# A change to a kernel

A Trainium2 kernel in Tile for eight cores. Each change is traced through the code before it is run; then its result is given, and at the end why.

## The inputs

From the reference program:

~~~python
kernel_name = 'mk_sandwich_d1_jaxref_r8_aa481d'
_drawn_inputs = setup_float32
def setup_float32(seed: int=0):
    np.random.seed(seed)
    _w = jnp.asarray
    def _L0_attn_setup():
        import jax, jax.numpy as jnp
        import numpy as np
        B, N, C = (2, 256, 128)
        H = 16
        D = C // H
        key = jax.random.key(0)
        ks = jax.random.split(key, 5)
        s = 0.02
        return {'x': jax.random.normal(ks[0], (B, N, C), dtype=jnp.float32), 'qkv_w': jax.random.normal(ks[1], (C, 3 * C), dtype=jnp.float32) * s, 'qkv_b': jax.random.normal(ks[2], (3 * C,), dtype=jnp.float32) * s, 'proj_w': jax.random.normal(ks[3], (C, C), dtype=jnp.float32) * s, 'proj_b': jax.random.normal(ks[4], (C,), dtype=jnp.float32) * s}
    _L0_attn_in = _L0_attn_setup()
    def _L0_ffn_setup():
        import jax, jax.numpy as jnp
        import numpy as np
        D_IN, D_HID = (128, 512)
        def _ternary(key, shape):
            return jax.random.randint(key, shape, -1, 2).astype(jnp.float32)
        def _tlin(x, w, s):
            return jnp.einsum('bsi,oi->bso', x, w) * s
        key = jax.random.key(0)
        ks = jax.random.split(key, 12)
        inv = lambda fan: 1.0 / np.sqrt(fan).astype(np.float32)
        return {'x': jax.random.normal(ks[0], (4, 256, D_IN), dtype=jnp.float32), 'w1_w': _ternary(ks[1], (D_HID, D_IN)), 'w1_s': jax.random.uniform(ks[2], (D_HID,), dtype=jnp.float32) * inv(D_IN), 'w2_w': _ternary(ks[3], (D_HID, D_IN)), 'w2_s': jax.random.uniform(ks[4], (D_HID,), dtype=jnp.float32) * inv(D_IN), 'h1_w': _ternary(ks[5], (D_HID, D_HID)), 'h1_s': jax.random.uniform(ks[6], (D_HID,), dtype=jnp.float32) * inv(D_HID), 'h2_w': _ternary(ks[7], (D_HID, D_HID)), 'h2_s': jax.random.uniform(ks[8], (D_HID,), dtype=jnp.float32) * inv(D_HID), 'w3_w': _ternary(ks[9], (D_IN, D_HID)), 'w3_s': jax.random.uniform(ks[10], (D_IN,), dtype=jnp.float32) * inv(D_HID)}
    _L0_ffn_in = _L0_ffn_setup()
    _d = {'L0_attn_x': _L0_attn_in['x'], 'L0_attn_qkv_w': _L0_attn_in['qkv_w'], 'L0_attn_qkv_b': _L0_attn_in['qkv_b'], 'L0_attn_proj_w': _L0_attn_in['proj_w'], 'L0_attn_proj_b': _L0_attn_in['proj_b'], 'L0_ffn_w1_w': _L0_ffn_in['w1_w'], 'L0_ffn_w1_s': _L0_ffn_in['w1_s'], 'L0_ffn_w2_w': _L0_ffn_in['w2_w'], 'L0_ffn_w2_s': _L0_ffn_in['w2_s'], 'L0_ffn_h1_w': _L0_ffn_in['h1_w'], 'L0_ffn_h1_s': _L0_ffn_in['h1_s'], 'L0_ffn_h2_w': _L0_ffn_in['h2_w'], 'L0_ffn_h2_s': _L0_ffn_in['h2_s'], 'L0_ffn_w3_w': _L0_ffn_in['w3_w'], 'L0_ffn_w3_s': _L0_ffn_in['w3_s']}
    _x0 = _d['L0_attn_x']
    _d['L0_attn_x'] = jax.random.normal(jax.random.fold_in(jax.random.key(0), 1), (16, 512, 128), dtype=_x0.dtype)
    del _x0
    return _d
def setup_float32(seed=0):
    import zlib
    import numpy as np
    out = dict(_drawn_inputs(seed))
    spreads = {}
    factors = {}
    for name, (base, spread) in spreads.items():
        noise = np.random.default_rng([zlib.crc32(name.encode()), seed]).standard_normal(out[name].shape)
        drawn = base * np.exp(spread * noise) if base else spread * noise
        out[name] = jnp.asarray(drawn.astype(out[name].dtype))
    for name, factor in factors.items():
        out[name] = (out[name] * factor).astype(out[name].dtype)
    return out
def setup_inputs():
    return {k: jnp.asarray(v).astype(jnp.bfloat16) for k, v in setup_float32(0).items()}
~~~

## The kernel

This version passes the check below. Parts that the changes do not touch are left out, as marked.

~~~python
import numpy as np
import concourse.bass as bass
import concourse.tile as tile
from concourse import mybir
from concourse.libnrt import PhysicalAddress
from concourse.replica_groups import get_cc_xor_peer_info
from concourse.libnrt import get_dma_mask_from_physical, logical_to_physical_core_id
from concourse.masks import make_identity
F32 = mybir.dt.float32
BF = mybir.dt.bfloat16
I32 = mybir.dt.int32
AF = mybir.ActivationFunctionType
OP = mybir.AluOpType
ET = mybir.EngineType
AX = mybir.AxisListType
P = 128
C = 128
H = 16
D = 8
EPS = 1e-5
SCALE = float(D) ** -0.5
SAFE = 70.0
UNITS = ((0, 0, (0, 1)), (0, 1, (0, 1)), (1, 0, (0, 1)), (1, 1, (0,)), (1, 1, (1,)))
class Op:
    def __init__(self, eng, dur, fn, deps=(), prio=50, cols=0, need=None, frees=()):
        self.eng = eng if isinstance(eng, tuple) else (eng,)
        self.dur, self.fn, self.prio, self.need = dur, fn, prio, need
        self.cols, self.weight = cols if isinstance(cols, tuple) else (cols, cols)
        self.deps = [d for d in deps if d is not None]
        self.frees = list(frees)
        self.banks = ()
        self.table = None
class Planner:
    HOP = {"ACT": 230, "DVE": 130, "PE": 130, "POOL": 200}
    def __init__(self):
        self.ops = []
        self.last = None
    def add(self, *a, **k):
        op = Op(*a, **k)
        op.id = len(self.ops)
        self.ops.append(op)
        return op
    def plan(self, t0, prio):
        free = {"PE": t0, "ACT": t0, "DVE": t0, "POOL": t0}
        avail = [t0] * 8
        ticks = {}
        table = "exp"
        n = len(self.ops)
        end = [None] * n
        banks = [()] * n
        wait = [len(o.deps) for o in self.ops]
        users = [[] for _ in range(n)]
        for o in self.ops:
            for d in o.deps:
                users[d.id].append(o)
        pending = {}
        def admit(o):
            e = o.eng[0]
            hop = self.HOP[e]
            r = t0
            for d in o.deps:
                r = max(r, end[d.id] + (hop if d.eng != o.eng else 60 if e == "DVE" else 0))
            pending[o.id] = (r, o)
        for o in self.ops:
            if not wait[o.id]:
                admit(o)
        order = []
        while pending:
            tail = self.last is not None and end[self.last.id] is not None
            cand = {}
            got = {}
            for r, o in pending.values():
                start = r
                for e in o.eng:
                    if free[e] > start:
                        start = free[e]
                if o.need:
                    if o.need not in got:
                        got[o.need] = self.pick(o.need, avail, tail)
                    bk = got[o.need]
                    if bk is None:
                        continue
                    for b in bk:
                        if avail[b] + 130 > start:
                            start = avail[b] + 130
                cand.setdefault(o.eng[0], []).append((start, prio[o.id], o.id, o))
            pick = None
            for c in cand.values():
                first = min(c)[0]
                x = min((y for y in c if y[0] <= first + 120), key=lambda y: (y[1], y[0], y[2]))
                if x[1] >= 7:
                    span = (x[3].dur + x[3].cols * 0.7) * 0.6
                    soon = [y for y in c if y[1] < 7 and y[0] < x[0] + span]
                    if soon:
                        x = min(soon, key=lambda y: (y[1], y[0], y[2]))
# ... lines 96 to 127 left out
        return end, order, banks
    def run(self, t0, prio=None):
        end, order, banks = self.plan(t0, prio or [o.prio for o in self.ops])
        for o in order:
            o.banks = banks[o.id]
        for o in order:
            o.fn(*([o.banks] if o.need else []))
    @staticmethod
    def pick(need, avail, tail):
        if need == "pair2":
            ks = sorted((k for k in range(3) if avail[2 * k] is not None and avail[2 * k + 1] is not None),
                        key=lambda k: max(avail[2 * k], avail[2 * k + 1]))
            if len(ks) < 2:
                return None
            return (2 * ks[0], 2 * ks[0] + 1, 2 * ks[1], 2 * ks[1] + 1)
        kind, n = need
        pool = (6, 7) if kind == "m" and not tail else range(8)
        bs = sorted((b for b in pool if avail[b] is not None), key=lambda b: avail[b])
        if kind == "m" and tail and len(bs) < 4:
            return None
        return tuple(bs[:n]) if len(bs) >= n else None
def input_shard_spec():
    return {"L0_attn_x": (("core_a", "core_b", "hbm"), None, None)}
def kernel(tc, ins, outs):
# ... lines 152 to 154 left out
    import contextlib
    es = contextlib.ExitStack()
    with es:
        cst = es.enter_context(tc.sbuf_pool(name="cst", bufs=1))
        wk = es.enter_context(tc.sbuf_pool(name="wk", bufs=3))
        sm = es.enter_context(tc.sbuf_pool(name="sm", bufs=6))
        ptp = es.enter_context(tc.sbuf_pool(name="ptp", bufs=8))
        psum = es.enter_context(tc.psum_pool(name="psum", bufs=1))
        pair = [psum.tile([P, 2, 512], F32, name=f"pair{k}", offset=4096 * k) for k in range(3)]
        solo = [psum.tile([P, 512], F32, name=f"solo{k}", offset=2048 * k) for k in range(8)]
        def bank(b, shape=None, dt=F32):
            v = solo[b][:]
            if dt == BF:
                v = v.bitcast(BF)
            if shape is None:
                return v[:, 0:512]
            size = 1
            for d in shape:
                size *= d
            names = "abc"[:len(shape)]
            return v[:, 0:size].rearrange(f"p ({' '.join(names)}) -> p {' '.join(names)}", **dict(zip(names[1:], shape[1:])))
        es.enter_context(tc.manual_schedule(engines={ET.Activation, ET.PE, ET.DVE, ET.Pool}))
        x_sb = [cst.tile([P, 2, 2, C], BF, name=f"x{b}") for b in range(2)]
        wqkv = cst.tile([P, 384], BF, name="wqkv")
        brow0 = cst.tile([1, 384], BF, name="brow0")
        bvB = cst.tile([P, 128], BF, name="bvB")
        pbB = cst.tile([P, 128], BF, name="pbB")
        projw = cst.tile([P, 128], BF, name="projw")
        qkvb = ins["L0_attn_qkv_b"]
        nc.sync.dma_start(out=x_sb[0][:], in_=x_in[0, :, :].rearrange("(u p t) c -> p u t c", u=2, t=2))
        nc.scalar.dma_start(out=wqkv[:], in_=ins["L0_attn_qkv_w"][:, :])
        nc.sync.dma_start(out=brow0[:], in_=qkvb[:].unsqueeze(0))
        nc.sync.dma_start(out=x_sb[1][:], in_=x_in[1, :, :].rearrange("(u p t) c -> p u t c", u=2, t=2))
        nc.sync.dma_start(out=bvB[:], in_=qkvb[256:384].unsqueeze(0).broadcast_to([P, 128]))
        nc.sync.dma_start(out=pbB[:], in_=ins["L0_attn_proj_b"][:].unsqueeze(0).broadcast_to([P, 128]))
        wnat = {}
        snat = {}
        for nm, o, i in (("w1", 512, 128), ("w2", 512, 128), ("h1", 512, 512), ("h2", 512, 512), ("w3", 128, 512)):
            oc = o // P
            wnat[nm] = cst.tile([P, oc, i], BF, name=f"wn_{nm}")
            snat[nm] = cst.tile([P, oc], BF, name=f"sn_{nm}")
# ... lines 196 to 198 left out
                nc.sync.dma_start(out=projw[:], in_=ins["L0_attn_proj_w"][:, :])
        ident = cst.tile([P, P], BF, name="ident")
        make_identity(nc, ident[:])
        nhalf = cst.tile([P, 4], F32, name="nhalf")
        nc.gpsimd.memset(nhalf[:], -0.5)
        one1 = cst.tile([1, 1], BF, name="one1")
        nc.vector.memset(one1[:], 1.0)
        one_row = cst.tile([1, P], BF, name="one_row")
        nc.vector.memset(one_row[:], 1.0)
        warm = cst.tile([1, 1], F32, name="warm")
        nc.scalar.activation(warm[:], one1[:], AF.Exp)
        onec = cst.tile([P, 1], BF, name="onec")
        nc.vector.memset(onec[:], 1.0)
        wqk = cst.tile([P, 2, 4, P], BF, name="wqk")
        nc.vector.memset(wqk[:], 0.0)
        brow = cst.tile([1, 2, 4, P], BF, name="brow")
        nc.vector.memset(brow[:], 0.0)
        nc.vector.memset(brow[:, 1, :, :].rearrange("p j (i e) -> p (j i) e", i=4)[:, :, D:D + 1], 1.0)
        negmax = [cst.tile([P, 4, 512], BF, name=f"negmax{b}") for b in range(2)]
        vaug = [cst.tile([P, 4, H, 32], BF, name=f"vaug{b}") for b in range(2)]
        nc.gpsimd.memset(negmax[0][:].rearrange("p j q -> p (j q)").bitcast(F32), 0.0)
        nc.vector.memset(vaug[0][:].rearrange("p k h e -> p (k h e)").bitcast(F32), 0.0)
        nc.vector.memset(vaug[0][:, :, :, D:D + 1], 1.0)
        serial = [0]
        class Norm:
            def __init__(self, n):
                serial[0] += 1
                k = serial[0]
                self.n = n
                self.st = cst.tile([P, n, 6], F32, name=f"st{k}")
                self.mv = cst.tile([P, n, 2], F32, name=f"mv{k}")
                self.ve = cst.tile([P, n, 1], F32, name=f"ve{k}")
                self.r = cst.tile([P, n, 1], F32, name=f"rs{k}")
            def stats(self, srcs):
                for k, v in enumerate(srcs):
                    nc.vector.bn_stats(self.st[:, k, :], v)
                for k in range(self.n):
                    nc.vector.bn_aggr(self.mv[:, k, :], self.st[:, k, :])
            def rstd(self):
                nc.gpsimd.tensor_scalar(self.ve[:], self.mv[:, :, 1:2], EPS, None, op0=OP.add)
                nc.gpsimd.tensor_tensor(self.r[:], self.ve[:], nhalf[:, 0:self.n].unsqueeze(2), op=OP.pow)
            def mean(self, t):
                return self.mv[:, t, 0:1]
            def rs(self, t):
                return self.r[:, t, :]
        xn = [cst.tile([P, 4, C], BF, name=f"xn{b}") for b in range(2)]
        norm0 = [Norm(4), Norm(4)]
        def ln_stats(b):
            norm0[b].stats([x_sb[b][:, u, t, :] for u in range(2) for t in range(2)])
        def ln_apply(b):
            for k in range(4):
                nc.vector.tensor_scalar(xn[b][:, k, :], x_sb[b][:, k // 2, k % 2, :], norm0[b].mean(k), norm0[b].rs(k), op0=OP.subtract, op1=OP.mult)
        ln_stats(0)
        norm0[0].rstd()
        wsq = cst.tile([P, 256], BF, name="wsq")
        nc.scalar.activation(wsq[:], wqkv[:, 0:256], AF.Square)
        bsq = cst.tile([1, 256], BF, name="bsq")
        nc.scalar.activation(bsq[:], brow0[:, 0:256], AF.Square)
        for s in range(2):
            nc.scalar.copy(
                wqk[:, s, :, :].rearrange("p j (i e) -> p j i e", i=4)[:, :, :, 0:D],
                wqkv[:, s * 128:(s + 1) * 128].rearrange("p (j i e) -> p j i e", j=4, i=4),
            )
        for s in range(2):
            nc.scalar.copy(
                brow[:, s, :, :].rearrange("p j (i e) -> p j i e", i=4)[:, :, :, 0:D],
                brow0[:, s * 128:(s + 1) * 128].rearrange("p (j i e) -> p j i e", j=4, i=4),
            )
        cps = bank(6)[0:1, 0:256]
        nc.tensor.matmul(cps, lhsT=onec[:], rhs=wsq[:], start=True, stop=False)
        nc.tensor.matmul(cps, lhsT=one1[:], rhs=bsq[:], start=False, stop=True)
        hn = cst.tile([1, 32], F32, name="hn")
        nc.vector.tensor_reduce(hn[:], cps.rearrange("p (g e) -> p g e", e=D), axis=AX.X, op=OP.add)
        hp = cst.tile([1, 16], F32, name="hp")
        nc.vector.tensor_tensor(hp[:], hn[:, 0:16], hn[:, 16:32], op=OP.mult)
        hm = cst.tile([1, 1], F32, name="hm")
        nc.vector.reduce_max(hm[:], hp[:], axis=AX.X)
        flag = cst.tile([1, 1], I32, name="flag")
        limit = (SAFE / (129.0 * SCALE)) ** 2
        nc.vector.tensor_scalar(flag[:], hm[:], limit, None, op0=OP.is_gt)
        bcol = cst.tile([P, 8], F32, name="bcol")
        bps = bank(7)[:, 0:8]
        for s in range(2):
            for j in range(4):
                nc.tensor.matmul(bps[:, s * 4 + j:s * 4 + j + 1], lhsT=brow[:, s, j, :], rhs=one1[:], start=True, stop=True)
        unsafe = nc.values_load(flag[0:1, 0:1], engines=[ET.PE, ET.DVE], min_val=0, max_val=1)
        ln_apply(0)
        nc.vector.tensor_copy(bcol[:], bps)
        qT = [[cst.tile([P, 512], BF, name=f"qT{b}{j}") for j in range(4)] for b in range(2)]
        kT = [[cst.tile([P, 512], BF, name=f"kT{b}{j}") for j in range(4)] for b in range(2)]
        xnTs = [cst.tile([P, 512], BF, name=f"xnT{b}") for b in range(2)]
        def turn_x(b, bk):
            tp = bank(bk, dt=BF)
            for k in range(4):
                nc.tensor.transpose(tp[:, k * P:(k + 1) * P], xn[b][:, k, :], ident[:])
        def turn_x_evac(b, bk):
            nc.vector.tensor_copy(xnTs[b][:], bank(bk, dt=BF))
        def qk_mm(b, j, which, bk):
            nc.tensor.matmul(bank(bk), lhsT=wqk[:, which, j, :], rhs=xnTs[b][:], start=True, stop=True)
        def qk_evac(b, j, which, bk, act=False, slow=False):
            bias = bcol[:, which * 4 + j:which * 4 + j + 1]
            dst = (qT, kT)[which][b][j]
            if act:
                nc.scalar.activation(dst[:], bank(bk), AF.Identity, bias=bias)
            elif which == 0 and not slow:
                nc.vector.scalar_tensor_tensor(dst[:], bank(bk), bias, negmax[b][:, j, :], op0=OP.add, op1=OP.add)
            else:
                nc.vector.tensor_scalar(dst[:], bank(bk), bias, None, op0=OP.add)
        def v_mm(b, bk):
            for k in range(4):
                nc.tensor.matmul(bank(bk)[:, k * P:(k + 1) * P], lhsT=xnTs[b][:, k * P:(k + 1) * P], rhs=wqkv[:, 256:384], start=True, stop=True)
        def v_evac(b, bk):
            nc.vector.tensor_tensor(
                vaug[b][:, :, :, 0:D], bank(bk, (4, H, D)),
                bvB[:].rearrange("p (h e) -> p h e", e=D).unsqueeze(1).broadcast_to([P, 4, H, D]), op=OP.add)
        def row_max(b):
            with tc.If(unsafe):
                turn_x(b, 6)
                turn_x_evac(b, 6)
                for j in range(4):
                    for w in range(2):
                        qk_mm(b, j, w, 6 + w)
                        qk_evac(b, j, w, 6 + w, slow=True)
                mx = wk.tile([P, 4, 4, 4], F32, name="mx")
                for j in range(4):
                    for t in range(4):
                        for i in range(4):
                            ps = bank(6 + i % 2)
                            nc.tensor.matmul(ps, lhsT=qT[b][j][32 * i:32 * i + 32, t * P:(t + 1) * P],
                                             rhs=kT[b][j][32 * i:32 * i + 32, :], start=True, stop=True, tile_position=(32 * i, 0))
                            nc.vector.reduce_max(mx[:, t, j, i:i + 1], ps, axis=AX.X)
                for j in range(4):
                    mp = wk.tile([P, 4, P], BF, name="mp")
                    nc.vector.memset(mp[:], 0.0)
                    nc.vector.tensor_scalar(mp[:].rearrange("p t (i e) -> p t i e", i=4)[:, :, :, D], mx[:, :, j, :], -1.0, None, op0=OP.mult)
                    tp = bank(6 + j % 2, dt=BF)
                    for t in range(4):
                        nc.tensor.transpose(tp[:, t * P:(t + 1) * P], mp[:, t, :], ident[:])
                    nc.vector.tensor_copy(negmax[b][:, j, :], tp)
        wT = {}
        wS = {}
        for nm in wnat:
            oc, i = wnat[nm].shape[1], wnat[nm].shape[2]
            wS[nm] = (cst.tile([P, oc, i], BF, name=f"ws_{nm}"), cst.tile([P, oc], F32, name=f"sf_{nm}"))
            wT[nm] = cst.tile([P, i // P, oc, P], BF, name=f"wT_{nm}")
        def scale_weight(nm, a, lo, hi):
            ws, sf = wS[nm]
            if a == 0 and lo == 0:
                nc.gpsimd.tensor_scalar(sf[:], snat[nm][:], 0.5 if nm == "w2" else 1.0, None, op0=OP.mult)
            nc.gpsimd.tensor_scalar(ws[:, a, lo:hi], wnat[nm][:, a, lo:hi], sf[:, a:a + 1], None, op0=OP.mult)
        def turn_weight(nm, g, bk):
            ws = wS[nm][0]
            oc, i = ws.shape[1], ws.shape[2]
            ic = i // P
            for n, (k, a) in enumerate([(k, a) for k in range(ic) for a in range(oc)][g * 4:g * 4 + 4]):
                src = ws[:, a, :].rearrange("p (m c) -> p c m", c=ic)[:, k, :] if ic > 1 else ws[:, a, :]
                nc.tensor.transpose(bank(bk, dt=BF)[:, n * P:(n + 1) * P], src, ident[:])
        def turn_weight_evac(nm, g, bk):
            flat = wT[nm][:].rearrange("p k a o -> p (k a o)")
            nc.vector.tensor_copy(flat[:, g * 4 * P:(g + 1) * 4 * P], bank(bk, dt=BF))
        NU = len(UNITS)
        nq = [P * len(ts) for _, _, ts in UNITS]
# ... lines 361 to 367 left out
        pts = {}
        def scores(g, bks):
            u, j, ks = groups[g]
            b, qh, ts = UNITS[u]
            q0 = qh * 256 + ts[0] * P
            n = nq[u]
            for x, kt in enumerate(ks):
                for i in range(4):
                    nc.tensor.matmul(pair[bks[i] // 2][:, bks[i] % 2, :].rearrange("p (k q) -> p k q", q=n)[:, x, :], lhsT=kT[b][j][32 * i:32 * i + 32, kt * P:(kt + 1) * P],
                                     rhs=qT[b][j][32 * i:32 * i + 32, q0:q0 + n],
                                     start=True, stop=True, tile_position=(32 * i, 0))
        def expo(g, c, bks):
            u, j, ks = groups[g]
            pt = ptp.tile([P, 2, len(ks), nq[u]], BF, name="pt")
            nc.scalar.activation(pt[:].rearrange("p h k q -> p h (k q)"), pair[bks[2 * c] // 2][:], AF.Exp, scale=SCALE)
            pts[g, c] = pt
        def units(nm, shape, dt=BF):
            return [cst.tile([P] + shape(len(UNITS[u][2])), dt, name=f"{nm}{u}") for u in range(NU)]
# ... lines 386 to 404 left out
        def nt(u):
            return range(len(UNITS[u][2]))
        def av(u, j, gs, bk):
            b, qh, ts = UNITS[u]
            po = bank(bk, (len(ts), 4, D + 1))
            begin = True
            for g in gs:
                for i in range(4):
                    for x, kt in enumerate(groups[g][2]):
                        for t in nt(u):
                            nc.tensor.matmul(po[:, t, i, :], lhsT=pts[g, i // 2][:, i % 2, x, t * P:(t + 1) * P],
                                             rhs=vaug[b][:, kt, 4 * j + i, 0:D + 1],
                                             start=begin, stop=(kt == 3), skip_group_check=True)
                            begin = False
        def av_evac(u, j, bk):
            n = len(nt(u))
            po = bank(bk, (n, 4, D + 1))
            rc = rec[u][:, :, 4 * j:4 * j + 4, :]
            nc.vector.reciprocal(rc, po[:, :, :, D:D + 1])
            nc.vector.tensor_tensor(o_sb[u][:, :, 4 * j:4 * j + 4, :], po[:, :, :, 0:D], rc.broadcast_to([P, n, 4, D]), op=OP.mult)
        def avt(u, j, gs, bk):
            b = UNITS[u][0]
            for g in gs:
                for x, kt in enumerate(groups[g][2]):
                    for i in range(4):
                        nc.tensor.matmul(bank(bk)[32 * i:32 * i + 32, 0:nq[u]], lhsT=vaug[b][:, kt, 4 * j + i, :], rhs=pts[g, i // 2][:, i % 2, x, :],
                                         start=(kt == 0), stop=(kt == 3), skip_group_check=True, tile_position=(0, 32 * i))
        def avt_evac(u, j, bk):
            nc.vector.tensor_copy(oU[u][:, j, :], bank(bk)[:, 0:nq[u]])
        def turn_o(u, bk):
            tp = bank(bk, (len(nt(u)), 4, P), BF)
            for t in nt(u):
                for j in range(4):
                    nc.tensor.transpose(tp[:, t, j, :], oU[u][:, j, t * P:(t + 1) * P], ident[:])
        def turn_o_evac(u, bk):
            n = len(nt(u))
            tp = bank(bk, (n, H, 32), BF)
            nc.vector.reciprocal(rec[u][:], tp[:, :, :, D:D + 1])
            nc.vector.tensor_tensor(o_sb[u][:], tp[:, :, :, 0:D], rec[u][:].broadcast_to([P, n, H, D]), op=OP.mult)
        def xpart(u):
            b, qh, ts = UNITS[u]
            return x_sb[b][:, qh, ts[0]:ts[-1] + 1, :]
        def proj_bias(u, bk):
            for t in nt(u):
                nc.tensor.matmul(bank(bk)[:, t * P:(t + 1) * P], lhsT=one_row[:], rhs=pbB[0:1, :], start=(t == 0), stop=False, skip_group_check=True)
        def proj(u, bk, direct):
            for t in nt(u):
                nc.tensor.matmul(bank(bk)[:, t * P:(t + 1) * P], lhsT=oT[u][:, t * P:(t + 1) * P], rhs=projw[:], start=not direct, stop=True, skip_group_check=direct)
        def resid(u, nm, src):
            for t in nt(u):
                nc.vector.scalar_tensor_tensor(x1[u][:, t, :], src(t), nm.rs(t), xpart(u)[:, t, :], op0=OP.mult, op1=OP.add)
        def recenter(u, nm):
            for t in nt(u):
                nc.vector.tensor_tensor(mr[u][:, t, :], nm.mean(t), nm.rs(t), op=OP.mult)
                nc.vector.tensor_scalar(x1[u][:, t, :], x1[u][:, t, :], mr[u][:, t, :], None, op0=OP.subtract)
        def nshift(u, nm):
            nc.gpsimd.tensor_tensor(mr[u][:], nm.mv[:, :, 0:1], nm.r[:], op=OP.mult)
            nc.gpsimd.tensor_scalar(mr[u][:], mr[u][:], -1.0, None, op0=OP.mult)
        def out_shift(u, nm):
            nm.rstd()
            nc.gpsimd.tensor_tensor(nm.ve[:], nm.mv[:, :, 0:1], nm.r[:], op=OP.mult)
            nc.gpsimd.tensor_tensor(nm.ve[:], mr[u][:], nm.ve[:], op=OP.subtract)
        def out_scale(u, nm, bk):
            for t in nt(u):
                nc.scalar.activation(y[u][:, t, :], bank(bk)[:, t * P:(t + 1) * P], AF.Identity, bias=nm.ve[:, t, :], scale=nm.rs(t))
        def out_add(u):
            nc.gpsimd.tensor_tensor(yo[u][:], y[u][:], x1[u][:], op=OP.add)
        def apply2(u, nm):
            for t in nt(u):
                nc.vector.tensor_scalar(xn2[u][:, t, :], x1[u][:, t, :], nm.mean(t), nm.rs(t), op0=OP.subtract, op1=OP.mult)
        def turn2(u, src, bk):
            for t in nt(u):
                nc.tensor.transpose(bank(bk, dt=BF)[:, t * P:(t + 1) * P], src(t), ident[:])
        def turn2_evac(u, dst, bk):
            nc.vector.tensor_copy(dst[:], bank(bk, dt=BF)[:, 0:nq[u]])
        HALF = (slice(0, 2), slice(2, 4))
        def half(u, bk):
            return bank(bk, (2, nq[u]))
        def layer_in(w, u, h, bk):
            for o in range(2):
                nc.tensor.matmul(half(u, bk)[:, o, :], lhsT=wT[w][:, 0, 2 * h + o, :], rhs=xn2T[u][:], start=True, stop=True)
        def layer_h(w, src, u, h, os_, is_, bk):
            for o in os_:
                for i in is_:
                    nc.tensor.matmul(half(u, bk)[:, o, :], lhsT=wT[w][:, i, 2 * h + o, :], rhs=src[u][:, i, :],
                                     start=(i == 0 and o == 0), stop=(i == 3), skip_group_check=True)
        def out_mm(u, bk):
            for t in nt(u):
                for i in range(4):
                    nc.tensor.matmul(bank(bk)[:, t * P:(t + 1) * P], lhsT=h2[u][:, i, t * P:(t + 1) * P], rhs=wT["w3"][:, i, 0, :], start=(i == 0), stop=(i == 3))
        def out_center(u, nm, bk):
            for t in nt(u):
                nc.vector.tensor_scalar(y[u][:, t, :], bank(bk)[:, t * P:(t + 1) * P], nm.mean(t), None, op0=OP.subtract)
        def out_final(u, nm):
            for t in nt(u):
                nc.vector.scalar_tensor_tensor(yo[u][:, t, :], y[u][:, t, :], nm.rs(t), x1[u][:, t, :], op0=OP.mult, op1=OP.add)
        slots = []
        for u in range(NU):
            if UNITS[u][:2] not in slots:
                slots.append(UNITS[u][:2])
        gath = [cst.tile([P, 8, 2, C], BF, name=f"gath{s}") for s in range(len(slots))]
        def part(u, r):
            ts = UNITS[u][2]
            return gath[slots.index(UNITS[u][:2])][:, r, ts[0]:ts[-1] + 1, :]
        out_v = out.rearrange("(r b) (q p t) c -> p r b q t c", b=2, q=2, t=2)
        cch = []
        def open_cc():
            cch.append(es.enter_context(tc.collective(replica_groups=[list(range(8))], shared_outs=[g[:] for g in gath], sems=NU)))
        def send(us_):
            cc = cch[0]
            for arm in tc.SwitchCoreId([ET.Pool, ET.SP], n=128):
                rank = arm.logical % 8
                root = arm.logical - rank
                rp = PhysicalAddress.from_phys(logical_to_physical_core_id(root, arm.node_id_4), node_id=arm.node_id_4)
                if rank == 0:
                    tot = 0
                    for r in range(1, 8):
                        sp = logical_to_physical_core_id(root + r, arm.node_id_4)
                        tot += bin(get_dma_mask_from_physical(sp, rp.phys)).count("1")
                    for s, (b, qh) in enumerate(slots):
                        mine = [u for u in us_ if UNITS[u][:2] == (b, qh)]
                        if not mine:
                            continue
                        cc.wait_entry_barrier(synchronizes=[gath[s][:]])
                        for u in mine:
                            nc.gpsimd.tensor_copy(part(u, 0), yo[u][:])
                        for u in mine:
                            cc.wait_inc(cc.sems[u], tot, acquire=[gath[s][:]])
                        nc.sync.dma_start(out=out_v[:, :, b, qh, :, :], in_=gath[s][:])
                else:
                    mask = get_dma_mask_from_physical(arm.pa.phys, rp.phys)
                    for u in us_:
                        cc.remote_dma(part(u, rank), yo[u][:], remote_sem=cc.sems[u], pid=rp.pnc, routing_id=rp.rid, dma_engine_mask=mask)
        row_max(0)
        turn_x(0, 6)
        turn_x_evac(0, 6)
        for w in range(2):
            qk_mm(0, 0, w, 7 - w)
            qk_evac(0, 0, w, 7 - w, act=(w == 1))
        pl = Planner()
        n = len(groups)
        def evac(src, dur, fn, prio, eng="DVE", deps=(), which=None):
            k = 0 if which is None else which
            return pl.add(eng, dur, lambda: fn(src.banks[k]), [src] + list(deps), prio, frees=[(src, which)])
        ready = {}
        vready = {}
        def plan_qk(b, j, w, dep, prio):
            m = pl.add("PE", 20, lambda bks: qk_mm(b, j, w, bks[0]), dep, prio, cols=512, need=("m", 1))
            ready.setdefault((b, j), []).append(evac(m, 660, lambda bk: qk_evac(b, j, w, bk), prio))
        def plan_v(b, dep, prio):
            m = pl.add("PE", 20, lambda bks: v_mm(b, bks[0]), dep, prio, cols=512, need=("m", 1))
            vready[b] = evac(m, 602, lambda bk: v_evac(b, bk), prio)
        ready[0, 0] = []
        plan_qk(0, 1, 0, (), 0.1)
        plan_qk(0, 1, 1, (), 0.2)
        plan_v(0, (), 0.3)
        for j in (2, 3):
            for w in range(2):
                plan_qk(0, j, w, (), 0.4 + j)
        st1 = pl.add("DVE", 1150, lambda: ln_stats(1), (), 1.5)
        pw1 = pl.add("POOL", 1300, norm0[1].rstd, [st1], 0)
        ap1 = pl.add("DVE", 900, lambda: ln_apply(1), [pw1], 4.5)
        def aug1():
            nc.gpsimd.memset(vaug[1][:].rearrange("p k h e -> p (k h e)").bitcast(F32), 0.0)
            nc.gpsimd.memset(vaug[1][:, :, :, D:D + 1], 1.0)
        va1 = pl.add("POOL", 1300, aug1, (), 1.2)
        nm1 = pl.add("POOL", 881, lambda: nc.gpsimd.memset(negmax[1][:].rearrange("p j q -> p (j q)").bitcast(F32), 0.0), (), 1)
        def arm1(bks):
            row_max(1)
        rm1 = pl.add(("PE", "DVE"), 700, arm1, [ap1, nm1], 5, need=("m", 2))
        rm1.frees = [(rm1, None)]
        tx1 = pl.add("PE", 20, lambda bks: turn_x(1, bks[0]), [rm1], 5, cols=512, need=("m", 1))
        tx1e = evac(tx1, 331, lambda bk: turn_x_evac(1, bk), 5)
        plan_v(1, [tx1e, va1], 6.9)
        for j in range(4):
            for w in range(2):
                plan_qk(1, j, w, [tx1e], 6 + j)
        scaled = {}
        wready = {}
        def plan_weight(nm, prio, step):
            i = wnat[nm].shape[2]
            ops = []
            for a in range(wnat[nm].shape[1]):
                for lo in range(0, i, step):
                    ops.append(pl.add("POOL", 60 + 4 * step, lambda a=a, lo=lo: scale_weight(nm, a, lo, lo + step), (), prio))
            wready[nm] = []
            for g in range(wnat[nm].shape[1] * i // P // 4):
                t = pl.add("PE", 20, lambda bks, g=g: turn_weight(nm, g, bks[0]), ops, prio, cols=512, need=("m", 1))
                wready[nm].append(evac(t, 331, lambda bk, g=g: turn_weight_evac(nm, g, bk), prio))
        plan_weight("w1", 11, 128)
        plan_weight("w2", 12, 128)
        plan_weight("h1", 13, 256)
        plan_weight("h2", 15.2, 256)
        plan_weight("w3", 15.3, 256)
        pl.add("POOL", 1500, open_cc, (), 12.6)
        S = {}
        E = {}
        A = {}
        for g in range(n):
            u, j, ks = groups[g]
            b = UNITS[u][0]
            S[g] = pl.add("PE", 220, lambda bks, g=g: scores(g, bks), ready[b, j] + [S.get(g - 1)], 0, cols=(512, 512), need="pair2")
            E[g] = []
            for c in range(2):
                prev = E[g][0] if c else (E[g - 1][1] if g else None)
                e = pl.add("ACT", 904, lambda g=g, c=c: expo(g, c, S[g].banks), [S[g], prev], 1)
                e.frees = [(S[g], 2 * c), (S[g], 2 * c + 1)]
                E[g].append(e)
            if g + 1 == n or groups[g + 1][:2] != (u, j):
                gs = [k for k in range(n) if groups[k][:2] == (u, j)]
                ready_ = [E[k][c] for k in gs for c in range(2)] + [vready[b]]
                if u == z:
                    m = pl.add("PE", 100 + 27 * 8 * nq[u] // P, lambda bks, u=u, j=j, gs=gs: av(u, j, gs, bks[0]), ready_, 1, cols=(0, 144 * nq[u] // P), need=("m", 1))
                    A[u, j] = evac(m, 330, lambda bk, u=u, j=j: av_evac(u, j, bk), 1)
                else:
                    m = pl.add("PE", 220, lambda bks, u=u, j=j, gs=gs: avt(u, j, gs, bks[0]), ready_, 1, cols=4 * nq[u], need=("m", 1))
                    A[u, j] = evac(m, 65 + 134 * nq[u] // P, lambda bk, u=u, j=j: avt_evac(u, j, bk), 1)
        last = E[n - 1][1]
        pl.last = last
        done = {}
        def plan_unit(u):
# ... lines 626 to 630 left out
            if not late:
                t = pl.add("PE", 30, lambda bks: turn_o(u, bks[0]), ready_, q, cols=512 * k, need=(kind, 1))
                ready_ = [evac(t, 260 + 170 * k, lambda bk: turn_o_evac(u, bk), q)]
            t = pl.add("PE", 30, lambda bks: turn2(u, lambda t: o_sb[u][:, t, :, :].rearrange("p h e -> p (h e)"), bks[0]), ready_, q, cols=128 * k, need=(kind, 1))
            t = evac(t, 200, lambda bk: turn2_evac(u, oT[u], bk), q)
            if late:
                p0 = pl.add("PE", 30, lambda bks: proj_bias(u, bks[0]), [A[u, 0], last], 2.5, cols=128 * k, need=(kind, 1))
                p = pl.add("PE", 30, lambda: proj(u, p0.banks[0], True), [t, p0], q, cols=128 * k)
            else:
                p = pl.add("PE", 30, lambda bks: proj(u, bks[0], False), [t], q, cols=128 * k, need=(kind, 1))
            na, nb, ny = Norm(k), Norm(k), Norm(k)
            if late:
                st = pl.add("DVE", 300 * k, lambda: na.stats([bank(p0.banks[0])[:, t * P:(t + 1) * P] for t in nt(u)]), [p], q)
            else:
                c = evac(p, 335, lambda bk: nc.vector.tensor_tensor(pa[u][:], bank(bk, (k, C)), pbB[:].unsqueeze(1).broadcast_to([P, k, C]), op=OP.add), q)
# ... lines 646 to 675 left out
                gt = pl.add("DVE", 65 + 535 * k, lambda: nc.vector.scalar_tensor_tensor(us[u][:], th[u][:], 1.0, a_sb[u][:], op0=OP.add, op1=OP.mult), [tt], q)
                half_us = [gt, gt]
            gs = []
            for h, sl in enumerate(HALF):
                m = pl.add("PE", 20, lambda bks, h=h: layer_in("w2", u, h, bks[0]), ([xt] if late else half_us) + wready["w2"], q, cols=256 * k, need=(kind, 1))
                gs.append(evac(m, 65 + 268 * k, lambda bk, sl=sl: nc.vector.tensor_tensor(gT[u][:, sl, :], half(u, bk), us[u][:, sl, :], op=OP.mult), q, deps=[half_us[h]]))
            def direct(w, src, dst, sdeps, pr):
                a = [pl.add("PE", 20, lambda bks, h=h: layer_h(w, src, u, h, range(2), range(2), bks[0]), [sdeps[0], last] + wready[w], pr + 0.01 * h, cols=512 * k, need=("late", 1)) for h in range(2)]
                outs_ = []
                for h, sl in enumerate(HALF):
                    m = pl.add("PE", 0, lambda h=h: layer_h(w, src, u, h, range(2), range(2, 4), a[h].banks[0]), [a[h]] + sdeps, pr - 0.02 + 0.01 * h, cols=512 * k)
                    e = pl.add("ACT", 50 + 214 * k, lambda h=h, sl=sl: nc.scalar.activation(dst[u][:, sl, :], half(u, a[h].banks[0]), AF.Gelu), [m, a[h]], pr)
                    e.table = "gelu"
                    e.frees = [(a[h], None)]
                    outs_.append(e)
                return outs_
            if u < z - 2:
                es_ = []
                for h, sl in enumerate(HALF):
                    m = None
                    for o in range(2):
                        if o == 0:
                            m = a = pl.add("PE", 20, lambda bks, h=h: layer_h("h1", gT, u, h, [0], range(4), bks[0]), gs + wready["h1"], q + 1.5, cols=512 * k, need=("m", 1))
                        else:
                            m = pl.add("PE", 0, lambda h=h, a=a: layer_h("h1", gT, u, h, [1], range(4), a.banks[0]), [a], q + 1.4, cols=512 * k)
                    e = pl.add("DVE", 65 + 268 * k, lambda a=a, sl=sl: nc.vector.tensor_copy(hp1[u][:, sl, :], half(u, a.banks[0])), [a, m], q)
                    e.frees = [(a, None)]
                    es_.append(e)
# ... lines 704 to 709 left out
            pr = 6 if late else 14.5 + u
            m = pl.add("PE", 20, lambda bks: out_mm(u, bks[0]), h2s + wready["w3"], pr, cols=512 * k, need=("late", 1))
            st = pl.add("DVE", 300 * k, lambda: ny.stats([bank(m.banks[0])[:, t * P:(t + 1) * P] for t in nt(u)]), [m], pr)
            if not late:
                w = pl.add("POOL", (960 if k > 1 else 780) + 500, lambda: out_shift(u, ny), [st, rc], 0)
                c = evac(m, 170 * k, lambda bk: out_scale(u, ny, bk), pr, eng="ACT", deps=[w])
                return pl.add("POOL", 80 + 130 * k, lambda: out_add(u), [c, x], pr)
            w = pl.add("POOL", 780, ny.rstd, [st], 0)
            c = evac(m, 300 * k, lambda bk: out_center(u, ny, bk), pr, deps=[st])
            f = pl.add("DVE", 260 * k, lambda: out_final(u, ny), [c, w, rc], pr)
            return f
        fin = [plan_unit(u) for u in range(NU)]
        half_n = NU // 2
        pl.add("POOL", 2200, lambda: send(range(half_n)), fin[:half_n], 60)
        pl.add("POOL", 2200, lambda: send(range(half_n, NU)), fin, 60)
        pl.run(17000)
~~~

## The check

Each version is built for the chip and then run in the instruction-level simulator with its race detector on. The run must end, and the outputs must be finite and agree with the reference within bounds. A version can fail by a data race, a semaphore race, a deadlock, NaN or inf, wrong values, a read of memory that it has not written, or a refusal by the build. The simulator fills memory that was never written with NaN and refuses most reads of bytes that still belong to an earlier tile. Tile gives a tile its slot at its first write; tiles of one tag take their slots in the order in which the code first writes them, while other ready work may be reordered; a deadlock over slots is found when the kernel is built.

## Change 1, to the kernel above

~~~diff
--- before.py
+++ after.py
@@ -41,8 +41,8 @@
         self.ops.append(op)
         return op
     def plan(self, t0, prio):
-        free = {"PE": t0, "ACT": t0, "DVE": t0, "POOL": t0}
-        avail = [t0] * 8
+        free = dict(t0)
+        avail = [t0["PE"]] * 8
         ticks = {}
         table = "exp"
         n = len(self.ops)
@@ -57,7 +57,7 @@
         def admit(o):
             e = o.eng[0]
             hop = self.HOP[e]
-            r = t0
+            r = 0
             for d in o.deps:
                 r = max(r, end[d.id] + (hop if d.eng != o.eng else 60 if e == "DVE" else 0))
             pending[o.id] = (r, o)
@@ -205,8 +205,10 @@
         nc.vector.memset(one1[:], 1.0)
         one_row = cst.tile([1, P], BF, name="one_row")
         nc.vector.memset(one_row[:], 1.0)
+        epsc = cst.tile([P, 1], F32, name="epsc")
+        nc.vector.memset(epsc[:], EPS)
         warm = cst.tile([1, 1], F32, name="warm")
-        nc.scalar.activation(warm[:], one1[:], AF.Exp)
+        nc.scalar.activation(warm[:], one1[:], AF.Sqrt)
         onec = cst.tile([P, 1], BF, name="onec")
         nc.vector.memset(onec[:], 1.0)
         wqk = cst.tile([P, 2, 4, P], BF, name="wqk")
@@ -217,8 +219,8 @@
         negmax = [cst.tile([P, 4, 512], BF, name=f"negmax{b}") for b in range(2)]
         vaug = [cst.tile([P, 4, H, 32], BF, name=f"vaug{b}") for b in range(2)]
         nc.gpsimd.memset(negmax[0][:].rearrange("p j q -> p (j q)").bitcast(F32), 0.0)
-        nc.vector.memset(vaug[0][:].rearrange("p k h e -> p (k h e)").bitcast(F32), 0.0)
-        nc.vector.memset(vaug[0][:, :, :, D:D + 1], 1.0)
+        nc.gpsimd.memset(vaug[0][:].rearrange("p k h e -> p (k h e)").bitcast(F32), 0.0)
+        nc.gpsimd.memset(vaug[0][:, :, :, D:D + 1], 1.0)
         serial = [0]
         class Norm:
             def __init__(self, n):
@@ -237,73 +239,85 @@
             def rstd(self):
                 nc.gpsimd.tensor_scalar(self.ve[:], self.mv[:, :, 1:2], EPS, None, op0=OP.add)
                 nc.gpsimd.tensor_tensor(self.r[:], self.ve[:], nhalf[:, 0:self.n].unsqueeze(2), op=OP.pow)
+            def root(self):
+                nc.scalar.activation(self.ve[:], self.mv[:, :, 1:2], AF.Sqrt, bias=epsc[:])
+            def invert(self):
+                nc.vector.reciprocal(self.r[:], self.ve[:])
             def mean(self, t):
                 return self.mv[:, t, 0:1]
             def rs(self, t):
                 return self.r[:, t, :]
         xn = [cst.tile([P, 4, C], BF, name=f"xn{b}") for b in range(2)]
-        norm0 = [Norm(4), Norm(4)]
+        norm0 = [(Norm(2), Norm(2)), Norm(4)]
         def ln_stats(b):
             norm0[b].stats([x_sb[b][:, u, t, :] for u in range(2) for t in range(2)])
         def ln_apply(b):
             for k in range(4):
                 nc.vector.tensor_scalar(xn[b][:, k, :], x_sb[b][:, k // 2, k % 2, :], norm0[b].mean(k), norm0[b].rs(k), op0=OP.subtract, op1=OP.mult)
-        ln_stats(0)
-        norm0[0].rstd()
+        def ln0_apply(h):
+            for t in range(2):
+                nc.vector.tensor_scalar(xn[0][:, 2 * h + t, :], x_sb[0][:, h, t, :], norm0[0][h].mean(t), norm0[0][h].rs(t), op0=OP.subtract, op1=OP.mult)
+        for h in range(2):
+            norm0[0][h].stats([x_sb[0][:, h, t, :] for t in range(2)])
         wsq = cst.tile([P, 256], BF, name="wsq")
         nc.scalar.activation(wsq[:], wqkv[:, 0:256], AF.Square)
         bsq = cst.tile([1, 256], BF, name="bsq")
         nc.scalar.activation(bsq[:], brow0[:, 0:256], AF.Square)
-        for s in range(2):
+        def fill_wqk(s):
             nc.scalar.copy(
                 wqk[:, s, :, :].rearrange("p j (i e) -> p j i e", i=4)[:, :, :, 0:D],
                 wqkv[:, s * 128:(s + 1) * 128].rearrange("p (j i e) -> p j i e", j=4, i=4),
             )
-        for s in range(2):
+        def fill_brow(s):
             nc.scalar.copy(
                 brow[:, s, :, :].rearrange("p j (i e) -> p j i e", i=4)[:, :, :, 0:D],
                 brow0[:, s * 128:(s + 1) * 128].rearrange("p (j i e) -> p j i e", j=4, i=4),
             )
+        norm0[0][0].root()
+        fill_wqk(0)
+        fill_wqk(1)
+        norm0[0][1].root()
+        nc.scalar.activation(warm[:], one1[:], AF.Exp)
+        fill_brow(0)
+        fill_brow(1)
         cps = bank(6)[0:1, 0:256]
         nc.tensor.matmul(cps, lhsT=onec[:], rhs=wsq[:], start=True, stop=False)
         nc.tensor.matmul(cps, lhsT=one1[:], rhs=bsq[:], start=False, stop=True)
         hn = cst.tile([1, 32], F32, name="hn")
         nc.vector.tensor_reduce(hn[:], cps.rearrange("p (g e) -> p g e", e=D), axis=AX.X, op=OP.add)
+        norm0[0][0].invert()
         hp = cst.tile([1, 16], F32, name="hp")
         nc.vector.tensor_tensor(hp[:], hn[:, 0:16], hn[:, 16:32], op=OP.mult)
+        ln0_apply(0)
         hm = cst.tile([1, 1], F32, name="hm")
         nc.vector.reduce_max(hm[:], hp[:], axis=AX.X)
+        norm0[0][1].invert()
         flag = cst.tile([1, 1], I32, name="flag")
         limit = (SAFE / (129.0 * SCALE)) ** 2
         nc.vector.tensor_scalar(flag[:], hm[:], limit, None, op0=OP.is_gt)
         bcol = cst.tile([P, 8], F32, name="bcol")
         bps = bank(7)[:, 0:8]
-        for s in range(2):
-            for j in range(4):
-                nc.tensor.matmul(bps[:, s * 4 + j:s * 4 + j + 1], lhsT=brow[:, s, j, :], rhs=one1[:], start=True, stop=True)
-        unsafe = nc.values_load(flag[0:1, 0:1], engines=[ET.PE, ET.DVE], min_val=0, max_val=1)
-        ln_apply(0)
-        nc.vector.tensor_copy(bcol[:], bps)
         qT = [[cst.tile([P, 512], BF, name=f"qT{b}{j}") for j in range(4)] for b in range(2)]
         kT = [[cst.tile([P, 512], BF, name=f"kT{b}{j}") for j in range(4)] for b in range(2)]
         xnTs = [cst.tile([P, 512], BF, name=f"xnT{b}") for b in range(2)]
-        def turn_x(b, bk):
+        ALL = slice(0, 512)
+        def turn_x(b, bk, ks=range(4)):
             tp = bank(bk, dt=BF)
-            for k in range(4):
+            for k in ks:
                 nc.tensor.transpose(tp[:, k * P:(k + 1) * P], xn[b][:, k, :], ident[:])
-        def turn_x_evac(b, bk):
-            nc.vector.tensor_copy(xnTs[b][:], bank(bk, dt=BF))
-        def qk_mm(b, j, which, bk):
-            nc.tensor.matmul(bank(bk), lhsT=wqk[:, which, j, :], rhs=xnTs[b][:], start=True, stop=True)
-        def qk_evac(b, j, which, bk, act=False, slow=False):
+        def turn_x_evac(b, bk, sl=ALL):
+            nc.vector.tensor_copy(xnTs[b][:, sl], bank(bk, dt=BF)[:, sl])
+        def qk_mm(b, j, which, bk, sl=ALL):
+            nc.tensor.matmul(bank(bk)[:, sl], lhsT=wqk[:, which, j, :], rhs=xnTs[b][:, sl], start=True, stop=True)
+        def qk_evac(b, j, which, bk, act=False, slow=False, sl=ALL):
             bias = bcol[:, which * 4 + j:which * 4 + j + 1]
             dst = (qT, kT)[which][b][j]
             if act:
-                nc.scalar.activation(dst[:], bank(bk), AF.Identity, bias=bias)
+                nc.scalar.activation(dst[:, sl], bank(bk)[:, sl], AF.Identity, bias=bias)
             elif which == 0 and not slow:
-                nc.vector.scalar_tensor_tensor(dst[:], bank(bk), bias, negmax[b][:, j, :], op0=OP.add, op1=OP.add)
+                nc.vector.scalar_tensor_tensor(dst[:, sl], bank(bk)[:, sl], bias, negmax[b][:, j, sl], op0=OP.add, op1=OP.add)
             else:
-                nc.vector.tensor_scalar(dst[:], bank(bk), bias, None, op0=OP.add)
+                nc.vector.tensor_scalar(dst[:, sl], bank(bk)[:, sl], bias, None, op0=OP.add)
         def v_mm(b, bk):
             for k in range(4):
                 nc.tensor.matmul(bank(bk)[:, k * P:(k + 1) * P], lhsT=xnTs[b][:, k * P:(k + 1) * P], rhs=wqkv[:, 256:384], start=True, stop=True)
@@ -335,6 +349,9 @@
                     for t in range(4):
                         nc.tensor.transpose(tp[:, t * P:(t + 1) * P], mp[:, t, :], ident[:])
                     nc.vector.tensor_copy(negmax[b][:, j, :], tp)
+                if b == 0:
+                    qk_mm(0, 0, 0, 6)
+                    qk_evac(0, 0, 0, 6)
         wT = {}
         wS = {}
         for nm in wnat:
@@ -535,12 +552,20 @@
                     mask = get_dma_mask_from_physical(arm.pa.phys, rp.phys)
                     for u in us_:
                         cc.remote_dma(part(u, rank), yo[u][:], remote_sem=cc.sems[u], pid=rp.pnc, routing_id=rp.rid, dma_engine_mask=mask)
+        LO, HI = slice(0, 256), slice(256, 512)
+        turn_x(0, 6, (0, 1))
+        for s in range(2):
+            for j in range(4):
+                nc.tensor.matmul(bps[:, s * 4 + j:s * 4 + j + 1], lhsT=brow[:, s, j, :], rhs=one1[:], start=True, stop=True)
+        turn_x_evac(0, 6, LO)
+        nc.vector.tensor_copy(bcol[:], bps)
+        qk_mm(0, 0, 0, 5, LO)
+        qk_mm(0, 0, 1, 4, LO)
+        unsafe = nc.values_load(flag[0:1, 0:1], engines=[ET.PE, ET.DVE], min_val=0, max_val=1)
+        qk_evac(0, 0, 1, 4, act=True, sl=LO)
+        ln0_apply(1)
+        qk_evac(0, 0, 0, 5, sl=LO)
         row_max(0)
-        turn_x(0, 6)
-        turn_x_evac(0, 6)
-        for w in range(2):
-            qk_mm(0, 0, w, 7 - w)
-            qk_evac(0, 0, w, 7 - w, act=(w == 1))
         pl = Planner()
         n = len(groups)
         def evac(src, dur, fn, prio, eng="DVE", deps=(), which=None):
@@ -555,12 +580,18 @@
             m = pl.add("PE", 20, lambda bks: v_mm(b, bks[0]), dep, prio, cols=512, need=("m", 1))
             vready[b] = evac(m, 602, lambda bk: v_evac(b, bk), prio)
         ready[0, 0] = []
-        plan_qk(0, 1, 0, (), 0.1)
-        plan_qk(0, 1, 1, (), 0.2)
-        plan_v(0, (), 0.3)
+        tx0 = pl.add("PE", 20, lambda bks: turn_x(0, bks[0], (2, 3)), (), 0, cols=256, need=("m", 1))
+        tx0 = evac(tx0, 200, lambda bk: turn_x_evac(0, bk, HI), 0)
+        half0 = {}
+        for w in (1, 0):
+            m = pl.add("PE", 20, lambda bks, w=w: qk_mm(0, 0, w, bks[0], HI), [tx0], 0.05 + 3 * (1 - w), cols=256, need=("m", 1))
+            half0[w] = evac(m, 330, lambda bk, w=w: qk_evac(0, 0, w, bk, sl=HI), 0.05 + 3 * (1 - w))
+        plan_qk(0, 1, 0, [tx0], 0.1)
+        plan_qk(0, 1, 1, [tx0], 0.2)
+        plan_v(0, [tx0], 0.3)
         for j in (2, 3):
             for w in range(2):
-                plan_qk(0, j, w, (), 0.4 + j)
+                plan_qk(0, j, w, [tx0], 0.4 + j)
         st1 = pl.add("DVE", 1150, lambda: ln_stats(1), (), 1.5)
         pw1 = pl.add("POOL", 1300, norm0[1].rstd, [st1], 0)
         ap1 = pl.add("DVE", 900, lambda: ln_apply(1), [pw1], 4.5)
@@ -603,7 +634,7 @@
         for g in range(n):
             u, j, ks = groups[g]
             b = UNITS[u][0]
-            S[g] = pl.add("PE", 220, lambda bks, g=g: scores(g, bks), ready[b, j] + [S.get(g - 1)], 0, cols=(512, 512), need="pair2")
+            S[g] = pl.add("PE", 220, lambda bks, g=g: scores(g, bks), ready[b, j] + [S.get(g - 1)] + ([half0[1]] if j == 0 and b == 0 and g else []) + ([half0[0]] if j == 0 and b == 0 and u else []), 0, cols=(512, 512), need="pair2")
             E[g] = []
             for c in range(2):
                 prev = E[g][0] if c else (E[g - 1][1] if g else None)
@@ -722,4 +753,4 @@
         half_n = NU // 2
         pl.add("POOL", 2200, lambda: send(range(half_n)), fin[:half_n], 60)
         pl.add("POOL", 2200, lambda: send(range(half_n, NU)), fin, 60)
-        pl.run(17000)
+        pl.run({"PE": 15300, "ACT": 14900, "DVE": 15300, "POOL": 12000})
~~~

### Trace

1. Hunks in order.
- `plan`: `t0` becomes a dict; `avail` takes its PE value; `admit` starts at 0.
- New `epsc` [128,1] F32; `warm` now uses Sqrt first.
- The `vaug[0]` memsets move from DVE to Pool.
- `Norm` gains `root` (ACT) and `invert` (DVE). `norm0[0]` becomes two `Norm(2)`. `ln0_apply(h)` replaces `ln_apply(0)`.
- `fill_wqk` and `fill_brow` become functions, and ACT gets a second `warm` activation (Exp).
- `turn_x`, `turn_x_evac`, `qk_mm` and `qk_evac` take a token subset or a column slice.
- `row_max(0)` gains a full q projection at its end.
- The prologue computes columns 0:256 of `xnTs[0]`, `kT[0][0]` and `qT[0][0]`, using banks 6, 7, 5 and 4.
- The planner gets the HI half: `tx0`, `half0[1]`, `half0[0]`, and extra dependencies on the projections and on `S[g]`.
- `pl.run` receives a dict.

2. Does any visible use of `t0` still want a number? `free = dict(t0)` has the four keys that `free[e]` reads, and `avail` is a list of numbers. `r = 0` is raised by `if free[e] > start`. Part of `plan` is left out, so an unseen use cannot be checked. These numbers steer issue order and the choice of banks; `wait` counts still hold an op back until its dependencies are planned.

3. Normalisation of batch 0. `norm0[0][h].stats` gets `x_sb[0][:, h, t, :]` for t=0,1 and fills `mv` [128,2,2]. `root` computes `Sqrt(mv[:, :, 1:2] + epsc)` into `ve` [128,2,1]. `epsc` is memset on DVE before the first `root`, and a per-partition F32 bias is a legal ACT operand. `invert` takes the VectorE reciprocal of `ve`, which the Trainium skill recommends along with Sqrt. The result is (var+EPS)^-0.5, as `rstd` gave. The emission order is root(0), invert(0), `ln0_apply(0)`, with root(1) before invert(1) and `ln0_apply(1)`; all are ordinary tile accesses that receive semaphores.

4. Does anything still treat `norm0[0]` as one object? `ln_stats` and `ln_apply` are now called only with 1, where `norm0[1]` is `Norm(4)`; `norm0[1].rstd` is unchanged. No printed line calls either with 0. Parts of `plan_unit` are left out and cannot be judged.

5. Activation tables. Sqrt, Square, copy and then Exp are issued on ACT. The Trainium skill says the compiler back end puts a load before each activation that needs one, so a switch costs time only. `warm` is written twice on one engine and never read.

6. `vaug[0]` on Pool: zeros through an F32 view, then ones at `D:D + 1`. Each Pool core owns the same 16 partitions in both, so no core reads or overwrites another's. The DVE `v_evac` writes columns 0:8 later and the PE reads all 32; both follow these writers in program order.

7. The first half by hand. `turn_x(0, 6, (0, 1))` transposes `xn[0][:, 0..1]` into bf16 columns 0:256 of bank 6. `ln0_apply(0)` wrote exactly k = 0 and 1. Bank 6 previously held `cps`, whose reader `hn` comes earlier, so the overwrite waits for it. `turn_x_evac(..., LO)` copies 0:256. The eight `bps` matmuls sit in bank 7, each a complete one-column group, after `fill_brow`. `bcol` is then copied before either `qk_evac` reads it. `qk_mm` reads only `xnTs[0][:, 0:256]` and writes banks 5 and 4, 256 F32 columns each, well inside 2 KiB.

8. The evacuations: ACT reads bank 4 into `kT[0][0][:, 0:256]`; DVE reads bank 5 and `negmax[0][:, 0, 0:256]` (zeroed on Pool) into `qT[0][0][:, 0:256]`. One PSUM input each. The two engines use different banks, so these reads do not collide.

9. Banks 4 and 5 are new here as `solo` tiles before the `pair` tiles. `pair[2]` has offset 8192, the same bytes as `solo[4]` and `solo[5]`. In the first picks all `avail` are equal, so g=0 takes pairs 0 and 1, and pair 2 comes next. Can a score write there overtake the evacuation? The planner records no prologue use, so safety needs dependencies by address across both tiles. The old tail already reuses `pair` bytes as `solo`: `pick` returns any of `range(8)` once `tail` holds, and `direct` depends on `last` by planner order only. That reuse also needs address tracking between ACT's read and PE's write.

10. The direction differs, however: the old printed path seems to go from pair to solo once, while now it goes solo, pair, solo. If fixed-offset tiles had exclusive ownership for a whole lifetime, `pair[2]` would wait for a `solo[4]` used again in the tail. All eleven tiles are declared with explicit overlapping offsets, 28 KiB over 16 KiB, which points to placed aliases rather than allocated slots. This remains a point not closed by a printed line.

11. `row_max(0)`: the branch needs all four `xn[0]` blocks, and `ln0_apply(1)` precedes it. It uses PE and DVE only, as does the appended `qk_mm(0, 0, 0, 6)` with its `qk_evac`, and those match the engines of `values_load`. If taken, the slow path overwrote `qT[0][0]` without `negmax`; the appended pair rewrites all 512 columns with it. If not taken, the LO write stands and `negmax` is zero. `flag` is written before `values_load`.

12. The HI half. `tx0` transposes k = 2, 3 into columns 256:512 of bank 6 or 7, and its evac copies the same columns. `evac` binds `src` as a parameter, so rebinding `tx0` changes nothing in its closure. `half0[w]` uses `w=w`. Each writes 256:512 of a bank with `start=True` and reads the same columns back, so no unwritten column is read. `plan_qk` and `plan_v` now depend on `[tx0]`, and thus see a full `xnTs[0]`.

13. Scores. Unit 0 has q0 = 0, n = 256, so it reads `qT[0][0][:, 0:256]` only. Does group 0 stay in the LO keys? The `groups` list is left out; with n = 256 and 1024 columns per two banks' worth of heads, each 512-column bank holds two key tiles, and ks = (0, 1) comes first if they run in order. From g=1 on, `half0[1]` gates key tiles 2 and 3. Unit 1 has q0 = 256 and waits for `half0[0]` through `if j == 0 and b == 0 and u`. For j = 1 to 3 and b = 1 the full evacuations in `ready` gate.

14. Weighing. Collective sends and their semaphores are untouched. No unwritten read, lost dependency or wrong formula appears in the printed lines. The riskiest new access is the score write into `pair[2]` over `solo[4]` and `solo[5]`; address tracking, which the tail's `range(8)` reuse already requires, is what should order it. A build refusal or deadlock over these aliases is the main remaining risk. The forecast is a pass.

Verdict before the run: it passes the check (chance of passing: 74 in 100).

### Result

The version deadlocked.

~~~text
concourse.bass_interp.DeadlockException: Deadlock detected!
Tile pair2_111 (needed by I-661, InstMatmult from kernel.py::393) is waiting for a slot of tag 'offset=8192 bytes=4096 bufs=1 align_bytes=32' of pool 'psum' (bufs=1); live tiles on the bytes of that tag's free slots: solo4_116, solo5_117.
If tiles on the same bytes must be live at the same time, give one of them other bytes, for example with offset= or a larger ring window.
Core 0, ins I-662, InstMatmult from kernel.py::393 deadlocked waiting for instruction I-661, InstMatmult from kernel.py::393 to start in instruction I-662
Core 0, ins I-663, InstMatmult from kernel.py::393 deadlocked waiting for instruction I-662, InstMatmult from kernel.py::393 to start in instruction I-663
Core 0, ins I-667, InstMatmult from kernel.py::393 deadlocked waiting for instruction I-663, InstMatmult from kernels/tile_own_8
~~~

## Trying a fix

Steps 9 and 10 reached this fault and left it open. `pair2_111` waits for live `solo4_116` and `solo5_117` on offset 8192: the prologue's `qk_mm` calls first write those tiles, whose lives last into the tail. The prologue must borrow `pair[2]` itself, leaving `solo[4]` and `solo[5]` unwritten until the tail.

~~~diff
--- before.py
+++ after.py
@@ -164,5 +164,5 @@
         solo = [psum.tile([P, 512], F32, name=f"solo{k}", offset=2048 * k) for k in range(8)]
         def bank(b, shape=None, dt=F32):
-            v = solo[b][:]
+            v = solo[b][:] if b < 8 else pair[2][:, b - 8, :]
             if dt == BF:
                 v = v.bitcast(BF)
@@ -560,10 +560,10 @@
         turn_x_evac(0, 6, LO)
         nc.vector.tensor_copy(bcol[:], bps)
-        qk_mm(0, 0, 0, 5, LO)
-        qk_mm(0, 0, 1, 4, LO)
+        qk_mm(0, 0, 0, 9, LO)
+        qk_mm(0, 0, 1, 8, LO)
         unsafe = nc.values_load(flag[0:1, 0:1], engines=[ET.PE, ET.DVE], min_val=0, max_val=1)
-        qk_evac(0, 0, 1, 4, act=True, sl=LO)
+        qk_evac(0, 0, 1, 8, act=True, sl=LO)
         ln0_apply(1)
-        qk_evac(0, 0, 0, 5, sl=LO)
+        qk_evac(0, 0, 0, 9, sl=LO)
         row_max(0)
         pl = Planner()
~~~

Indices 8 and 9 name the halves of `pair[2]`, the same banks 4 and 5 as before. Its life now runs from the prologue to its last scores, and `solo[4]` and `solo[5]` start after it, as in the passing kernel. No PSUM is added. The planner picks only 0 to 7. The remaining risk is a second fault in the HI half or in the left-out `groups`, which likely start with key tiles 0 and 1. Chance of passing: 82 in 100.

The patched version passed the check.

The run confirms that the deadlock goes once the prologue no longer first writes `solo[4]` and `solo[5]`; the patched version was not run on a chip. The patch cures the fault and gives up no printed overlap. "must borrow `pair[2]` itself" is too strong: separate tiles on those bytes, used only in the prologue, would serve. "to its last scores" stops short: `expo` reads `pair[2]` after them. That `groups` starts with key tiles 0 and 1 was guessed at left-out lines.

## Why change 1 failed

Of overlapping tiles placed by offset, Tile keeps the first writes in program order, and each waits for the last use of those written earlier on its bytes. That is a rule of Tile, and the message shows it at work. The kernel was protected before the change because its printed prologue used only banks 6 and 7, which no pair covers, so pair use ended before the solo tiles on the pairs' bytes began. After the change `solo[4]` and `solo[5]` are first written in the prologue and, when the tail picks them again, last used after the scores that wait for them. The tail's picks are not printed; the message, which finds both tiles still live, is the evidence for that later use.

On a chip. The build stops while the instructions are being ordered, so no program exists and nothing reaches a chip.

The trace in hindsight. Step 10 went wrong. It stated the fault as a condition: with exclusive ownership, "`pair[2]` would wait for a `solo[4]` used again in the tail". It then set this aside because the eleven tiles cover 28 KiB of 16 KiB, "which points to placed aliases rather than allocated slots". Overlapping declarations show only that not all tiles are live together, since a slot is taken at first write.

Step 9 took the tail's reuse as a sign that tracking by address would order the score write after the evacuation. That reuse is equally explained by lifetimes: pair tiles finish before those solo tiles begin. The printed lines of `pick` support it: without `tail`, kind "m" is confined to `(6, 7)`, and only the tail opens `range(8)` to it; the kind "late" requests in `direct`, which always get `range(8)`, depend on `last`. That the "late" requests of `out_mm` also come after `last` rests on `h2s`, which left-out lines build. The new order solo, pair, solo breaks that separation, and was visible before the run.

Step 14 then forecast a pass on the point that step 10 left open.

To carry over. When a change gives an offset-placed tile an earlier first write or a later last use, list that tile's first and last access and those of every tile on the same bytes: if the intervals interleave, as in solo, pair, solo, the later one can wait for a slot that cannot come free.
